# A change to a kernel

A Trainium2 kernel in raw Bass. Each change is traced through the code before it is run; then its result is given, and at the end why.

## The inputs

From the reference program:

~~~python
kernel_name = 'mk_conv_attn_hybrid_d2_conv_nhwc256_r2_506969'
~~~

The reference program's inputs, by name, type and shape:

~~~text
x: float32 [8, 32, 25, 128]
L0_conv_W_in: float32 [512, 128]
L0_conv_conv_w: float32 [256, 4]
L0_conv_conv_b: float32 [256]
L0_conv_W_xproj: float32 [48, 256]
L0_conv_W_dt: float32 [256, 16]
L0_conv_b_dt: float32 [256]
L0_conv_A_log: float32 [256, 16]
L0_conv_D_skip: float32 [256]
L0_conv_W_out: float32 [128, 256]
L0_conv_ln_w: float32 [128]
L1_attn_W: float32 [128, 384]
L1_attn_proj_w: float32 [128, 128]
L1_attn_proj_b: float32 [128]
L1_ffn_Wr: float32 [128, 8]
L1_ffn_br: float32 [8]
L1_ffn_W1: float32 [8, 128, 256]
L1_ffn_b1: float32 [8, 256]
L1_ffn_W2: float32 [8, 256, 128]
L1_ffn_b2: float32 [8, 128]
L1_ffn_gamma: float32 [128]
L1_ffn_beta: float32 [128]
~~~

## The kernel

This version passes the check below. Parts that the changes do not touch are left out, as marked.

~~~python
import concourse.bass as bass
from concourse import mybir
from contextlib import ExitStack
class Signal:
    def __init__(self, sem, per_turn, primed=0):
        self.sem = sem
        self.per_turn = per_turn
        self.primed = primed
    def at(self, turn, k):
        return turn * self.per_turn + k + self.primed
class Order:
    def __init__(self, sem, per_turn):
        self.sem = sem
        self.per_turn = per_turn
        self.count = 0
    def after(self, engine, turn, ins):
        self.count += 1
        ins.then_inc(self.sem, 1)
        engine.wait_ge(self.sem, turn * self.per_turn + self.count)
def mamba_attention_moe(nc, x, w_in_t, conv_w, conv_b, w_xp_t, w_dt_t, b_dt, a_log, d_skip, w_out_t,
# ... lines 21 to 27 left out
    B, T, J, C = x.shape
    TOK = T * J
    P = 128
# ... lines 31 to 36 left out
    H = 8
    HD = C // H
    NE, _, F = w1.shape
    FC = F // P
    TOPK = 2
    TT = 100
    NT = TOK // TT
    HALF = TOK // 2
    ST = [(k * P, min(P, TOK - k * P)) for k in range((TOK + P - 1) // P)]
    NST = len(ST)
    BANK = 512
# ... lines 48 to 50 left out
    Q_PARTS = [0, 0, 1, 1, 0, 2]
    K_PARTS = [0, 1, 0, 1, 2, 0]
    KST = len(Q_PARTS) * HD
# ... lines 54 to 56 left out
    out_v = out.rearrange("n t j c -> n (t j) c").rearrange("n (k p) c -> n p k c", p=TT)
    ctx = ExitStack()
    with ctx:
        def sb(name, shape, dt=f32):
            return ctx.enter_context(nc.sbuf_tensor(name, shape, dt))
        def sem(name):
            return ctx.enter_context(nc.semaphore(name))
        def sig(name, per_turn=1):
            return Signal(sem(name), per_turn)
        freed = []
        def freeing(name, per_turn=1):
            freed.append(Signal(sem(name), per_turn, primed=1))
            return freed[-1]
# ... lines 70 to 82 left out
        w_r_sb = sb("w_r_sb", [P, NE])
        b_r_sb = sb("b_r_sb", [1, NE])
# ... lines 85 to 90 stand in the diff
        pick_c = sb("pick_c", [C_ROWS, NS, P], bf16)
        x_mean = sb("x_mean", [P, B])
        def by_chunk(name):
            return sb(name, [P, NC_, TOK])
        x_tok = sb("x_tok", [TT, NT, C])
# ... lines 96 to 101 left out
        xnT = sb("xnT", [P, TOK])
        conv_acc, z_act, xc, dt_sb, sp_e, sp_l = map(by_chunk, ("conv_acc", "z_act", "xc", "dt_sb", "sp_e", "sp_l"))
# ... lines 104 to 110 stand in the diff
        hst = sb("hst", [P, 2, TOK])
        g = sb("g", [P, 2, TOK])
        x_sum = sb("x_sum", [TT, NT, C])
        rms_v = sb("rms_v", [TT, 3, NT])
        def over(tile, size, rows=P, **dims):
            spec = " ".join(dims)
            return tile[0:rows, :, :].rearrange("p a b -> p (a b)")[:, 0:size].rearrange(f"p ({spec}) -> p {spec}", **dims)
        sq = over(sp_e, NT * C, rows=TT, k=NT, c=C)
        o_rms = over(z_act, NT * C, rows=TT, k=NT, c=C)
        def norm_tiles(name):
            return {k: sb(f"{name}_{k}", [TT, a, NT]) if k != "stats" else sb(f"{name}_{k}", [TT, NT, a])
                    for k, a in (("stats", 6), ("mv", 3), ("r", 2))}
# ... lines 123 to 142 stand in the diff
        oT = part_rest
        o_tok_v = o_tok[:, :, :, :].rearrange("p h i d -> p h (i d)")
# ... lines 145 to 157 stand in the diff
        top_w = sb("top_w", [B, 4])
        w_diag = sb("w_diag", [B, B, TOPK])
        w_all = sb("w_all", [P, B * TOPK])
        idx = sb("idx", [1, B * TOPK], u32)
        PS = ctx.enter_context(nc.psum_tensor("PS", [P, 8 * BANK], f32))
        def bank(b, cols=BANK):
            return PS[:, b * BANK:b * BANK + cols]
        def wide(b):
            return PS[:, b * BANK:b * BANK + TOK]
        def halves(b):
            return PS[:, b * BANK:(b + 2) * BANK].rearrange("p (a t) -> p a t", a=2)[:, :, 0:HALF]
# ... lines 169 to 175 stand in the diff
        fT_dram = nc.dram_tensor("fT_dram", (B, P, TOK), f32).ap()
        top_dram = nc.dram_tensor("top_dram", (B, TOPK), u32).ap()
# ... lines 178 to 203 left out
        sp_ln = sig("sp_ln")
        dt_ready = sig("dt_ready")
        u_ready = sig("u_ready")
        c_ready = sig("c_ready")
        NSTEP = NC_ * NS
        b_in = [sig(f"b_in{k}", 16 * NSTEP // NBB) for k in range(NBB)]
        dbu_ready = sig("dbu_ready", NSTEP)
        dA_ready = sig("dA_ready", NSTEP)
        scan_done = sig("scan_done", NSTEP)
        cb_up = sig("cb_up", NSTEP)
        g_ready = sig("g_ready", NSTEP)
        y_up = sig("y_up", NSTEP)
# ... lines 216 to 232 left out
        NSTK = 2 * len(Q_PARTS)
        stacks_in = sig("stacks_in", 16 * NSTK)
# ... lines 235 to 249 stand in the diff
        oT_up = sig("oT_up")
        oT_ready = sig("oT_ready")
        proj_up = sig("proj_up")
        t2_ready = freeing("t2_ready")
# ... lines 254 to 266 left out
        top_ready = sem("top_ready")
        top_moved = sem("top_moved")
# ... lines 269 to 300 stand in the diff
            return acc, kt, q, 4 * (acc // 2) + q, (acc % 2) * HALF
        NW = [0]
        @block.sync
        def _(sp):
            def load(dst, src):
                NW[0] += 16
                sp.dma_start(dst, src).then_inc(weights_in, 16)
# ... lines 308 to 328 left out
            def turn(n, m):
# ... lines 330 to 340 left out
                if n is not None:
# ... lines 342 to 345 left out
                    sp.dma_start(fT_dram[bass.ds(n, 1)].rearrange("o p f -> (o p) f"), fT[:, :]).then_inc(f_out.sem, 16)
# ... lines 347 to 349 left out
            turn(B - 1, None)
            sp.wait_ge(top_ready, 1)
            sp.dma_start(top_dram, top_i[:, 0:TOPK]).then_inc(top_moved, 16)
            sp.wait_ge(top_moved, 16)
# ... lines 354 to 376 stand in the diff
            nc.gpsimd.memset(w_dt_sb[:, :], 0.0).then_inc(weights_set, 1)
            nc.gpsimd.memset(ones[:, :], 1.0)
            nc.gpsimd.memset(neg_half[:, :], -0.5)
            pool_order.after(pool, 0, nc.gpsimd.memset(ident[:, :], 0.0))
# ... lines 381 to 390 left out
            def rsqrt(out_, in_):
                return nc.gpsimd.tensor_tensor(out_, in_, neg_half[0:in_.shape[0], 0:in_.shape[1]], ALU.pow)
            def turn(n, m):
                if m is not None:
# ... lines 395 to 404 left out
                    rsqrt(rms_v[:, 2, :], rms_v[:, 1, :]).then_inc(rms_ready.sem, 1)
                if n is not None:
                    pool.wait_ge(ln2_var.sem, ln2_var.at(n, 1))
                    rsqrt(norm2["r"][:, 1, :], norm2["r"][:, 0, :]).then_inc(ln2_std.sem, 1)
                if m is not None:
                    pool.wait_ge(ln1_var.sem, ln1_var.at(m, 1))
                    rsqrt(norm1["r"][:, 1, :], norm1["r"][:, 0, :]).then_inc(ln1_std.sem, 1)
            turn(None, 0)
# ... lines 413 to 430 stand in the diff
            act_order.after(act, 0, nc.scalar.activation(a_sb[:, :, :], a_sb[:, :, :], ACT.Exp))
            nc.scalar.mul(a_sb[:, :, :], a_sb[:, :, :], -1.0).then_inc(a_exp, 1)
# ... lines 433 to 437 left out
            def turn(n, m):
# ... lines 439 to 458 left out
                if m is not None:
# ... lines 460 to 473 left out
                    nc.scalar.activation(sp_l[:, :, :], sp_e[:, :, :], ACT.Ln, bias=1.0).then_inc(sp_ln.sem, 1)
                    act.wait_ge(dt_ready.sem, dt_ready.at(m, 1))
                for i in range(NSTEP):
                    if m is not None:
                        ck, s = divmod(i, NS)
                        if i >= 2:
                            act.wait_ge(scan_done.sem, scan_done.at(m, i - 1))
                        nc.scalar.activation(dA[:, i % 2, :].rearrange("p (j t) -> p j t", t=T)[:, :, 1:T],
# ... lines 482 to 499 stand in the diff
                    act.wait_ge(out_up.sem, out_up.at(m, 1))
                    nc.scalar.activation(sq[:, :, :], tokens(2), ACT.Square).then_inc(rms_sq.sem, 1)
                if n is not None:
                    act.wait_ge(oT_up.sem, oT_up.at(n, 1))
                    nc.scalar.copy(oT[:, :].rearrange("p (a t) -> p a t", a=2), halves(4)).then_inc(oT_ready.sem, 1)
# ... lines 505 to 507 left out
                if m is not None:
                    act.wait_ge(ln1T_up.sem, ln1T_up.at(m, 1))
                    nc.scalar.copy(lnT[:, :].rearrange("p (a t) -> p a t", a=2), halves(0)).then_inc(ln1T_ready.sem, 1)
# ... lines 511 to 513 left out
            turn(B - 1, None)
            for i in range(3):
# ... lines 516 to 542 stand in the diff
                dve_order_rt.after(dve, 0, nc.vector.tensor_tensor(
                    pick_c[:, :, :], pick_c[:, :, :],
                    ident[0:C_ROWS, 32 * q:32 * q + NS].unsqueeze(2).to_broadcast([C_ROWS, NS, P]), ALU.add))
            nc.vector.memset(w_diag[:, :, :], 0.0).then_inc(consts_dve, 1)
            dve.wait_ge(weights_in, NW[0])
            def norm_stats(then, tiles, src, eps):
                stats, mv, r = tiles["stats"], tiles["mv"], tiles["r"]
                for k in range(NT):
                    last = nc.vector.bn_stats(stats[:, k, :], src[:, k, :])
                then(last)
                even_m, even_m2, odd_m, odd_m2 = (stats[:, :, c] for c in (1, 2, 4, 5))
                nc.vector.tensor_tensor(mv[:, 0, :], even_m, odd_m, ALU.add)
                nc.vector.tensor_tensor(mv[:, 1, :], even_m, odd_m, ALU.subtract)
                then(nc.vector.tensor_tensor(mv[:, 2, :], even_m2, odd_m2, ALU.add))
                nc.vector.tensor_scalar(mv[:, 0, :], mv[:, 0, :], 0.5, None, ALU.mult)
                nc.vector.scalar_tensor_tensor(mv[:, 1, :], mv[:, 1, :], 0.25, mv[:, 1, :], ALU.mult, ALU.mult)
                then(nc.vector.tensor_scalar(mv[:, 2, :], mv[:, 2, :], 1.0 / C, eps, ALU.mult, ALU.add))
                return nc.vector.tensor_tensor(r[:, 0, :], mv[:, 2, :], mv[:, 1, :], ALU.add)
            def norm_apply(tiles, src, dst):
                for k in range(NT):
                    last = nc.vector.tensor_scalar(dst[:, k, :], src[:, k, :], tiles["mv"][:, 0, k:k + 1],
                                                   tiles["r"][:, 1, k:k + 1], ALU.subtract, ALU.mult)
                return last
            def turn(n, m):
# ... lines 567 to 570 left out
                def athen(ins):
                    dve_order_a.after(dve, n, ins)
# ... lines 573 to 598 left out
                if m is not None:
# ... lines 600 to 602 left out
                    for ck in range(NC_):
# ... lines 604 to 607 left out
                        for back in range(1, TAPS):
                            ins = nc.vector.scalar_tensor_tensor(
# ... lines 610 to 635 left out
                for i in range(NSTEP):
                    if m is not None:
# ... lines 638 to 646 left out
                        nc.vector.tensor_tensor(g[:, i % 2, :], hst[:, i % 2, :], wide(2), ALU.mult).then_inc(g_ready.sem, 1)
                    if n is not None:
                        for j in max_share(i):
                            kt, h = divmod(j, H)
                            rows = ST[kt][1]
# ... lines 652 to 667 stand in the diff
                        dve.wait_ge(y_up.sem, y_up.at(m, i + 1))
                        mthen(nc.vector.scalar_tensor_tensor(xc[:, ck, :], xc[:, ck, :], d_skip_sb[:, ck:ck + 1], wide(0),
                                                             ALU.mult, ALU.add))
                        nc.vector.tensor_tensor(conv_acc[:, ck, :].rearrange("p (t j) -> p j t", j=J),
                                                xc[:, ck, :].rearrange("p (j t) -> p j t", j=J),
# ... lines 673 to 679 stand in the diff
                    mthen(nc.vector.reduce_sum(rms_v[:, 0, :], sq[:, :, :], X))
                    nc.vector.tensor_scalar(rms_v[:, 1, :], rms_v[:, 0, :], 1.0 / C, 1e-6, ALU.mult, ALU.add).then_inc(ms_ready.sem, 1)
                if n is not None:
                    dve.wait_ge(oTok_up.sem, oTok_up.at(n, 1))
                    for b in range(4):
                        src = PS[0:TT, (4 + b) * BANK:(5 + b) * BANK].rearrange("p (k d) -> p k d", d=32)
                        last = nc.vector.reciprocal(o_rec[:, 16 * b:16 * (b + 1)], src[:, :, HD])
                    athen(last)
                    for b in range(4):
                        src = PS[0:TT, (4 + b) * BANK:(5 + b) * BANK].rearrange("p (k d) -> p k d", d=32)
                        rec = o_rec[:, 16 * b:16 * (b + 1)].unsqueeze(2).to_broadcast([TT, 16, HD])
                        last = nc.vector.tensor_tensor(o_tok[:, :, 2 * b:2 * b + 2, :].rearrange("p h i d -> p i h d"),
# ... lines 692 to 754 left out
            for k in range(TOPK):
                last = nc.vector.tensor_scalar(w_diag[:, :, k], ident[0:B, 0:B], top_w[:, 2 + k:3 + k], None, ALU.mult)
            last.then_inc(w_diag_ready, 1)
# ... lines 758 to 785 stand in the diff
            pe.wait_ge(consts_pool, 1)
            pe.wait_ge(consts_dve, 1)
            pe.wait_ge(weights_in, NW[0])
            def channel_major(src, b):
                for k in range(NT):
                    a, o = divmod(k * TT, HALF)
                    last = nc.tensor.transpose(PS[:, (b + a) * BANK + o:(b + a) * BANK + o + TT], src[:, k, :], ident[0:TT, 0:TT])
                return last
            def over_spans(b, lhsT, rhs, start=True, stop=True):
                for at, width in SPANS:
                    last = nc.tensor.matmul(PS[:, b * BANK + at:b * BANK + at + width], lhsT, rhs[:, at:at + width],
                                            start=start, stop=stop)
                return last
            def turn(n, m):
# ... lines 800 to 805 left out
                def max_scores(j):
                    kt, h = divmod(j, H)
                    at, rows = ST[kt]
# ... lines 809 to 811 left out
                    if j >= 2:
                        pe.wait_ge(smax_read.sem, smax_read.at(n, j - 1))
                    b = 4 + 2 * (j % 2)
                    for o, width in SPANS:
# ... lines 816 to 829 stand in the diff
                    if j == 0:
                        pe.wait_ge(max_in.sem, max_in.at(n, 16 * 3))
                    if j >= 2:
                        pe.wait_ge(probs_ready.sem, probs_ready.at(n, j - 1))
                    nc.tensor.matmul(bank(4 + j % 2, HALF)[0:rows], k_stack[:, h, at:at + rows],
                                     q_stack[:, h, q0:q0 + HALF], start=True, stop=True).then_inc(s_up.sem, 1)
                if n is not None:
                    pe.wait_ge(ln1T_ready.sem, ln1T_ready.at(n, 1))
                    pe.wait_ge(mean_read.sem, mean_read.at(n, 0))
                    over_spans(4, w_qkv_sb[:, 0:C], lnT).then_inc(q_up.sem, 1)
                    over_spans(6, w_qkv_sb[:, C:2 * C], lnT).then_inc(k_up.sem, 1)
# ... lines 841 to 854 left out
                if m is not None:
# ... lines 856 to 867 left out
                    for at, width in SPANS:
                        for ck in range(NC_):
                            last = nc.tensor.matmul(PS[:, at:at + width], w_xp_sb[:, ck, :],
# ... lines 871 to 878 left out
                for i in range(NSTEP):
                    if m is not None:
                        if i >= 1:
                            pe.wait_ge(g_ready.sem, g_ready.at(m, i))
                        over_spans(2, pick_c[:, i % NS, :], c_parts).then_inc(cb_up.sem, 1)
                        if i >= 1:
                            sum_states(i - 1)
# ... lines 886 to 904 stand in the diff
                    pe.wait_ge(o_copied.sem, o_copied.at(n, 4))
                    for k in range(NT):
                        for gr in range(2):
                            o = 4 * BANK + k * 2 * P + gr * P
                            last = nc.tensor.transpose(PS[0:TT, o:o + P], o_raw[:, gr, k:TOK:NT], ident[:, :])
                    last.then_inc(oTok_up.sem, 1)
                if m is not None:
                    pe.wait_ge(y_ready.sem, y_ready.at(m, NC_))
                    for k in range(NT):
                        for ck in range(NC_):
                            last = nc.tensor.matmul(PS[0:TT, 2 * BANK + k * C:2 * BANK + (k + 1) * C], conv_acc[:, ck, k * TT:(k + 1) * TT],
                                                    w_out_sb[:, ck, :], start=(ck == 0), stop=(ck == NC_ - 1))
                    last.then_inc(out_up.sem, 1)
                if n is not None:
# ... lines 919 to 928 left out
                    for k in range(NT):
                        last = nc.tensor.matmul(bank(6, 1), f_tok[:, k, :], ones[0:TT, 0:1], start=(k == 0), stop=(k == NT - 1))
# ... lines 931 to 938 left out
            pe.wait_ge(mean_read.sem, mean_read.at(B, 0))
            nc.tensor.matmul(PS[0:B, 0:NE], x_mean[:, :], w_r_sb[:, :], start=True, stop=False)
            nc.tensor.matmul(PS[0:B, 0:NE], ones[0:1, 0:B], b_r_sb[:, :], start=False, stop=True).then_inc(logits_up, 1)
            pe.wait_ge(routed, 1)
            nc.tensor.matmul(PS[0:B, BANK:BANK + NE], ones[0:B, 0:B], rt[:, 3, :], start=True, stop=True).then_inc(loads_up, 1)
            pe.wait_ge(w_diag_ready, 1)
# ... lines 945 to 967 stand in the diff
          'L1_ffn_gamma', 'L1_ffn_beta']
_TRANSPOSED = ('L0_conv_W_in', 'L0_conv_W_xproj', 'L0_conv_W_dt', 'L0_conv_W_out')
_BY_PARTITION = ('L0_conv_conv_b', 'L0_conv_b_dt', 'L0_conv_D_skip', 'L1_ffn_b1')
def kernel(**inputs):
# ... lines 972 to 977 left out
    for name in _NAMES:
# ... lines 979 to 985 left out
        args.append(nc.dram_tensor(f"in_{name}", a.shape, _mybir.dt.from_np(a.dtype), kind="ExternalInput").ap())
# ... lines 987 to 991 left out
~~~

## The check

Each version is built for the chip and then run in the instruction-level simulator with its race detector on. The run must end, and the outputs must be finite and agree with the reference within bounds. A version can fail by a data race, a semaphore race, a deadlock, NaN or inf, wrong values, a read of memory that it has not written, or a refusal by the build. The simulator fills memory that was never written with NaN and refuses most reads of bytes that still belong to an earlier tile.

## Change 1, to the kernel above

~~~diff
--- before.py
+++ after.py
@@ -85,6 +85,7 @@
         gamma_sb = sb("gamma_sb", [TT, C])
         beta_sb = sb("beta_sb", [TT, C])
         ident = sb("ident", [P, P])
+        ident_bf = sb("ident_bf", [P, P], bf16)
         group_avg = sb("group_avg", [P, P])
         ones = sb("ones", [P, P])
         neg_half = sb("neg_half", [P, NT])
@@ -104,7 +105,7 @@
         xd = sb("xd", [P, TOK])
         c_mid = sb("c_mid", [C_ROWS, TOK], bf16)
         c_parts = sb("c_parts", [C_ROWS, TOK], bf16)
-        NBB = 4
+        NBB = 3
         b_all = sb("b_all", [P, NBB, TOK])
         dbu = sb("dbu", [P, 2, TOK])
         dA = sb("dA", [P, 2, TOK])
@@ -123,20 +124,21 @@
         norm1 = norm_tiles("norm1")
         norm2 = norm_tiles("norm2")
         t1 = sb("t1", [TT, NT, C])
-        ln1_tok = sb("ln1_tok", [TT, NT, C])
+        ln1_tok = over(sp_l, NT * C, rows=TT, k=NT, c=C)
         lnT = sb("lnT", [P, TOK])
         q_part = sb("q_part", [P, 3, TOK], bf16)
         k_part = sb("k_part", [P, 3, TOK], bf16)
         part_rest = sb("part_rest", [P, TOK])
         c_rest = part_rest[0:C_ROWS, :]
         v_ext = sb("v_ext", [P, NST, H, 32])
-        NPROB = 4
+        NPROB = 8
         probs = sb("probs", [P, NPROB, HALF])
         q_stack = sb("q_stack", [KST + 3, H, TOK], bf16)
         k_stack = sb("k_stack", [KST + 3, H, TOK], bf16)
         q_max = sb("q_max", [P, NST, H])
-        m_row = sb("m_row", [H, TOK])
-        m_part = sb("m_part", [H, 3, TOK], bf16)
+        q_max_rest = sb("q_max_rest", [P, NST, H])
+        q_max_parts = sb("q_max_parts", [P, NST, H, 3], bf16)
+        m_rows = sb("m_rows", [H * 3, TOK], bf16)
         o_raw = sb("o_raw", [P, 2, TOK])
         o_rec = sb("o_rec", [TT, NT * H])
         o_tok = sb("o_tok", [TT, H, NT, HD])
@@ -145,13 +147,21 @@
         t2 = sb("t2", [TT, NT, C])
         f_tok = sb("f_tok", [TT, NT, C])
         fT = sb("fT", [P, TOK])
-        w1_e = over(conv_acc, TOPK * F, k=TOPK, f=F)
-        w2_e = over(dt_sb, TOPK * F, k=TOPK, a=FC, c=C)
-        w2_s = over(xc, TOPK * F, k=TOPK, a=FC, c=C)
-        hidden = [over(t, 2 * TOK, a=2, t=TOK)[:, i, :] for t in (sp_e, sp_l) for i in range(2)]
-        b1_e = sb("b1_e", [P, TOPK, FC])
-        b2_e = sb("b2_e", [1, TOPK, C])
-        b2_s = sb("b2_s", [1, C])
+        def pair(tile, size, rows=P, **dims):
+            both = over(tile, 2 * size, rows, z=2, **{"s": size})
+            spec = " ".join(dims)
+            return [both[:, z, :].rearrange(f"p ({spec}) -> p {spec}", **dims) for z in range(2)]
+        w1_e = pair(conv_acc, TOPK * F, k=TOPK, f=F)
+        w2_e = pair(dt_sb, TOPK * F, k=TOPK, a=FC, c=C)
+        w2_s = pair(xc, TOPK * F, k=TOPK, a=FC, c=C)
+        fT_e = [dbu[:, z, :] for z in range(2)]
+        hidden = [[t[:, i, :] for t in tiles for i in range(2)] for tiles in ((dA, hst), (g, sp_e))]
+        f_e = pair(probs, NT * C, rows=TT, k=NT, c=C)
+        t2_e = pair(b_all, NT * C, rows=TT, k=NT, c=C)
+        fin_e = [x_tok, x_sum]
+        b1_e = [sb(f"b1_e{z}", [P, TOPK, FC]) for z in range(2)]
+        b2_e = [sb(f"b2_e{z}", [1, TOPK, C]) for z in range(2)]
+        b2_s = [sb(f"b2_s{z}", [1, C]) for z in range(2)]
         rt = sb("rt", [NE, 16, NE])
         top_v = sb("top_v", [B, 8])
         top_i = sb("top_i", [B, 8], u32)
@@ -169,7 +179,6 @@
         def tokens(b):
             return PS[0:TT, b * BANK:(b + 2) * BANK].rearrange("p (k c) -> p k c", c=C)
         parts_dram = nc.dram_tensor("parts_dram", (2, P, 3, TOK), bf16).ap()
-        max_dram = nc.dram_tensor("max_dram", (H, 3, TOK), bf16).ap()
         b_dram = nc.dram_tensor("b_dram", (NS, TOK), f32).ap()
         t2_dram = nc.dram_tensor("t2_dram", (B, TT, NT * C), f32).ap()
         f_dram = nc.dram_tensor("f_dram", (B, TT, NT * C), f32).ap()
@@ -235,15 +244,15 @@
         NMAX = NST * H
         smax_up = sig("smax_up", NMAX)
         smax_read = sig("smax_read", NMAX)
+        max_split = sig("max_split")
         maxT_up = sig("maxT_up")
-        m_parts = sig("m_parts")
-        max_out = sig("max_out", 16)
-        max_in = sig("max_in", 16 * 3)
+        m_rows_ready = sig("m_rows_ready")
+        max_in = sig("max_in", 16 * H)
         NUNIT = 2 * 2 * NST * 4
         PER_ACC = NST * 4
         s_up = sig("s_up", NUNIT)
         probs_ready = sig("probs_ready", NUNIT)
-        pv_up = sig("pv_up", NUNIT)
+        pv_up = sig("pv_up", NUNIT // 4)
         o_copied = sig("o_copied", 4)
         oTok_up = sig("oTok_up")
         o_tok_ready = sig("o_tok_ready")
@@ -269,32 +278,39 @@
         w_diag_ready = sem("w_diag_ready")
         w_all_up = sem("w_all_up")
         w_all_ready = sem("w_all_ready")
-        e_w1_in = sig("e_w1_in", 16 * (2 * TOPK + 1))
-        e_w2_in = sig("e_w2_in", 16 * 2 * TOPK)
-        e_res_in = sig("e_res_in", 16 * 2)
-        e_w2_scaled = freeing("e_w2_scaled")
-        h_up = sig("h_up", TOPK * FC)
-        h_ready = freeing("h_ready", TOPK * FC)
-        y_e_up = freeing("y_e_up")
-        res_read = freeing("res_read")
-        lnf_var = sig("lnf_var")
-        lnf_std = sig("lnf_std")
-        lnf_ready = sig("lnf_ready")
-        fin_ready = freeing("fin_ready")
-        out_stored = freeing("out_stored", 16)
+        def sigs(name, per_turn=1):
+            return [sig(f"{name}{z}", per_turn) for z in range(2)]
+        def freeings(name, per_turn=1):
+            return [freeing(f"{name}{z}", per_turn) for z in range(2)]
+        e_w1_in = sigs("e_w1_in", 16 * (2 * TOPK + 1))
+        e_w2_in = sigs("e_w2_in", 16 * 2 * TOPK)
+        e_res_in = sigs("e_res_in", 16 * 2)
+        e_w2_scaled = freeings("e_w2_scaled")
+        h_up = sigs("h_up", TOPK * FC)
+        h_ready = freeings("h_ready", TOPK * FC)
+        y_e_up = freeings("y_e_up")
+        res_read = freeings("res_read")
+        lnf_var = sigs("lnf_var")
+        lnf_std = sigs("lnf_std")
+        lnf_ready = sigs("lnf_ready")
+        gamma_read = freeings("gamma_read")
+        fin_ready = freeings("fin_ready")
+        out_stored = freeings("out_stored", 16)
         dve_order_m = Order(sem("dve_order_m"), 26)
-        dve_order_a = Order(sem("dve_order_a"), 12)
+        dve_order_a = Order(sem("dve_order_a"), 11)
         dve_order_rt = Order(sem("dve_order_rt"), 0)
-        dve_order_e = Order(sem("dve_order_e"), 5)
+        dve_order_e = Order(sem("dve_order_e"), 10)
         act_order = Order(sem("act_order"), 0)
         pool_order = Order(sem("pool_order"), 0)
         pool_order_e = Order(sem("pool_order_e"), 2)
         block = ctx.enter_context(nc.Block())
+        MAX_STEPS = 12
+        UNIT_FROM = MAX_STEPS + 2
         def max_share(i):
-            return range(i * 2 * NMAX // NSTEP, min((i + 1) * 2 * NMAX // NSTEP, NMAX))
+            return range(i * NMAX // MAX_STEPS, (i + 1) * NMAX // MAX_STEPS) if i < MAX_STEPS else range(0)
         def unit_share(i):
-            j = i - NSTEP // 2
-            return range(j * 2 * NUNIT // NSTEP, (j + 1) * 2 * NUNIT // NSTEP) if j >= 0 else range(0)
+            j, steps = i - UNIT_FROM, NSTEP - UNIT_FROM
+            return range(j * NUNIT // steps, (j + 1) * NUNIT // steps) if j >= 0 else range(0)
         def unit(i):
             acc, rest = divmod(i, PER_ACC)
             kt, q = divmod(rest, 4)
@@ -354,23 +370,24 @@
             sp.dma_start(idx[:, :], top_dram.rearrange("(o b) k -> o (b k)", o=1)).then_inc(top_moved, 16)
             sp.wait_ge(top_moved, 32)
             sp.wait_ge(f_out.sem, f_out.at(B, 0))
-            with nc.sync.Fori(0, B) as n:
-                sp.wait_ge(h_ready.sem, h_ready.at(n, 0))
-                sp.dma_start(fT[:, :], fT_dram[bass.ds(n, 1)].rearrange("o p f -> (o p) f")).then_inc(e_w1_in.sem, 16)
-                experts = []
-                for k in range(TOPK):
-                    e = nc.sync.value_load(idx[0:1, bass.ds(n * TOPK + k, 1)], min_val=0, max_val=NE - 1)
-                    experts.append(e)
-                    sp.dma_start(w1_e[:, k, :], w1[bass.ds(e, 1)].rearrange("o d f -> (o d) f")).then_inc(e_w1_in.sem, 16)
-                    sp.dma_start(b1_e[:, k, :], b1[bass.ds(e, 1)].rearrange("o p c -> (o p) c")).then_inc(e_w1_in.sem, 16)
-                sp.wait_ge(e_w2_scaled.sem, e_w2_scaled.at(n, 0))
-                for k, e in enumerate(experts):
-                    sp.dma_start(w2_e[:, k, :, :], w2[bass.ds(e, 1)].rearrange("o (c p) d -> (o p) c d", p=P)).then_inc(e_w2_in.sem, 16)
-                    sp.dma_start(b2_e[:, k, :], b2[bass.ds(e, 1)]).then_inc(e_w2_in.sem, 16)
-                sp.wait_ge(res_read.sem, res_read.at(n, 0))
-                sp.dma_start(f_tok[:, :, :].rearrange("p k c -> p (k c)"), f_dram[bass.ds(n, 1)].rearrange("o p f -> (o p) f")).then_inc(e_res_in.sem, 16)
-                sp.wait_ge(fin_ready.sem, fin_ready.at(n, 0))
-                sp.dma_start(t2[:, :, :].rearrange("p k c -> p (k c)"), t2_dram[bass.ds(n, 1)].rearrange("o p f -> (o p) f")).then_inc(e_res_in.sem, 16)
+            with nc.sync.Fori(0, B // 2) as n:
+                for z in range(2):
+                    bt = n * 2 + z
+                    sp.wait_ge(h_ready[z].sem, h_ready[z].at(n, 0))
+                    sp.dma_start(fT_e[z], fT_dram[bass.ds(bt, 1)].rearrange("o p f -> (o p) f")).then_inc(e_w1_in[z].sem, 16)
+                    experts = []
+                    for k in range(TOPK):
+                        e = nc.sync.value_load(idx[0:1, bass.ds(bt * TOPK + k, 1)], min_val=0, max_val=NE - 1)
+                        experts.append(e)
+                        sp.dma_start(w1_e[z][:, k, :], w1[bass.ds(e, 1)].rearrange("o d f -> (o d) f")).then_inc(e_w1_in[z].sem, 16)
+                        sp.dma_start(b1_e[z][:, k, :], b1[bass.ds(e, 1)].rearrange("o p c -> (o p) c")).then_inc(e_w1_in[z].sem, 16)
+                    sp.wait_ge(e_w2_scaled[z].sem, e_w2_scaled[z].at(n, 0))
+                    for k, e in enumerate(experts):
+                        sp.dma_start(w2_e[z][:, k, :, :], w2[bass.ds(e, 1)].rearrange("o (c p) d -> (o p) c d", p=P)).then_inc(e_w2_in[z].sem, 16)
+                        sp.dma_start(b2_e[z][:, k, :], b2[bass.ds(e, 1)]).then_inc(e_w2_in[z].sem, 16)
+                    sp.wait_ge(fin_ready[z].sem, fin_ready[z].at(n, 0))
+                    sp.dma_start(f_e[z].rearrange("p k c -> p (k c)"), f_dram[bass.ds(bt, 1)].rearrange("o p f -> (o p) f")).then_inc(e_res_in[z].sem, 16)
+                    sp.dma_start(t2_e[z].rearrange("p k c -> p (k c)"), t2_dram[bass.ds(bt, 1)].rearrange("o p f -> (o p) f")).then_inc(e_res_in[z].sem, 16)
         @block.gpsimd
         def _(pool):
             nc.gpsimd.memset(w_xp_sb[:, :, :], 0.0)
@@ -413,18 +430,21 @@
             with nc.gpsimd.Fori(0, B - 1) as n:
                 turn(n, n + 1)
             turn(B - 1, None)
-            with nc.gpsimd.Fori(0, B) as n:
-                pool.wait_ge(lnf_var.sem, lnf_var.at(n, 1))
-                rsqrt(norm1["r"][:, 1, :], norm1["r"][:, 0, :]).then_inc(lnf_std.sem, 1)
-                pool.wait_ge(lnf_ready.sem, lnf_ready.at(n, 1))
-                pool.wait_ge(out_stored.sem, out_stored.at(n, 0))
+            with nc.gpsimd.Fori(0, B // 2) as n:
                 pool_order_e.count = 0
-                pool_order_e.after(pool, n, nc.gpsimd.tensor_tensor(
-                    o_rms[:, :, :], ln1_tok[:, :, :], gamma_sb[:, :].unsqueeze(1).to_broadcast([TT, NT, C]), ALU.mult))
-                pool_order_e.after(pool, n, nc.gpsimd.tensor_tensor(
-                    o_rms[:, :, :], o_rms[:, :, :], beta_sb[:, :].unsqueeze(1).to_broadcast([TT, NT, C]), ALU.add))
-                pool.wait_ge(e_res_in.sem, e_res_in.at(n, 32))
-                nc.gpsimd.tensor_tensor(o_rms[:, :, :], o_rms[:, :, :], t2[:, :, :], ALU.add).then_inc(fin_ready.sem, 1)
+                for z in range(2):
+                    pool.wait_ge(lnf_var[z].sem, lnf_var[z].at(n, 1))
+                    rsqrt(norm1["r"][:, 1, :], norm1["r"][:, 0, :]).then_inc(lnf_std[z].sem, 1)
+                    fin = fin_e[z][:, :, :]
+                    pool.wait_ge(lnf_ready[z].sem, lnf_ready[z].at(n, 1))
+                    pool.wait_ge(out_stored[z].sem, out_stored[z].at(n, 0))
+                    nc.gpsimd.tensor_tensor(fin, ln1_tok, gamma_sb[:, :].unsqueeze(1).to_broadcast([TT, NT, C]),
+                                            ALU.mult).then_inc(gamma_read[z].sem, 1)
+                    pool.wait_ge(gamma_read[z].sem, gamma_read[z].at(n, 1))
+                    pool_order_e.after(pool, n, nc.gpsimd.tensor_tensor(
+                        fin, fin, beta_sb[:, :].unsqueeze(1).to_broadcast([TT, NT, C]), ALU.add))
+                    pool.wait_ge(e_res_in[z].sem, e_res_in[z].at(n, 32))
+                    nc.gpsimd.tensor_tensor(fin, fin, t2_e[z], ALU.add).then_inc(fin_ready[z].sem, 1)
         @block.scalar
         def _(act):
             act.wait_ge(weights_in, NW[0])
@@ -482,18 +502,17 @@
                                              dt_sb[:, ck, :].rearrange("p (j t) -> p j t", t=T)[:, :, 1:T],
                                              ACT.Exp, scale=a_sb[:, ck, s:s + 1]).then_inc(dA_ready.sem, 1)
                     if n is not None:
-                        if i == NSTEP // 2 - 1:
-                            act.wait_ge(m_parts.sem, m_parts.at(n, 1))
-                            act.dma_start(max_dram, m_part[:, :, :]).then_inc(max_out.sem, 16)
-                            act.wait_ge(max_out.sem, max_out.at(n, 16))
-                            for a in range(3):
-                                act.dma_start(q_stack[KST + a:KST + a + 1, :, :],
-                                              max_dram[:, a, :].rearrange("(o h) t -> o h t", o=1)).then_inc(max_in.sem, 16)
+                        if i == MAX_STEPS:
+                            act.wait_ge(maxT_up.sem, maxT_up.at(n, 1))
+                            nc.scalar.copy(m_rows[:, :], PS[0:3 * H, 4 * BANK:4 * BANK + TOK]).then_inc(m_rows_ready.sem, 1)
+                            act.wait_ge(m_rows_ready.sem, m_rows_ready.at(n, 1))
+                            for h in range(H):
+                                act.dma_start(q_stack[KST:KST + 3, h, :], m_rows[3 * h:3 * (h + 1), :]).then_inc(max_in.sem, 16)
                         for j in unit_share(i):
                             rows = ST[unit(j)[1]][1]
                             act.wait_ge(s_up.sem, s_up.at(n, j + 1))
-                            if j >= NPROB:
-                                act.wait_ge(pv_up.sem, pv_up.at(n, j - NPROB + 1))
+                            if j >= NPROB and j % 4 == 0:
+                                act.wait_ge(pv_up.sem, pv_up.at(n, (j - NPROB) // 4 + 1))
                             nc.scalar.activation(probs[0:rows, j % NPROB, :], bank(4 + j % 2, HALF)[0:rows], ACT.Exp,
                                                  scale=ATT_SCALE).then_inc(probs_ready.sem, 1)
                 if m is not None:
@@ -516,27 +535,34 @@
                 act.wait_ge(rt_ready, i + 1)
                 src, dst = [(rt[:, 1, :], rt[:, 2, :]), (rt[:, 5, :], rt[:, 6, :]), (top_w[:, 0:1], top_w[:, 1:2])][i]
                 nc.scalar.activation(dst, src, ACT.Exp).then_inc(rt_exp, 1)
-            with nc.scalar.Fori(0, B) as n:
-                act.wait_ge(e_w1_in.sem, e_w1_in.at(n, e_w1_in.per_turn))
-                act.wait_ge(y_e_up.sem, y_e_up.at(n, 0))
-                for i in range(TOPK * FC):
-                    k, fc = divmod(i, FC)
-                    act.wait_ge(h_up.sem, h_up.at(n, i + 1))
-                    nc.scalar.activation(hidden[i], wide(2 * (i % 2)), ACT.Gelu, bias=b1_e[:, k, fc:fc + 1]).then_inc(h_ready.sem, 1)
-                act.wait_ge(fin_ready.sem, fin_ready.at(n, 1))
-                act.dma_start(out_v[bass.ds(n, 1)].rearrange("o p k c -> (o p) k c"), o_rms[:, :, :]).then_inc(out_stored.sem, 16)
-            act.wait_ge(out_stored.sem, out_stored.at(B, 0))
+            with nc.scalar.Fori(0, B // 2) as n:
+                for z in range(2):
+                    act.wait_ge(e_w1_in[z].sem, e_w1_in[z].at(n, e_w1_in[z].per_turn))
+                    act.wait_ge(y_e_up[z].sem, y_e_up[z].at(n, 0))
+                    for i in range(TOPK * FC):
+                        k, fc = divmod(i, FC)
+                        act.wait_ge(h_up[z].sem, h_up[z].at(n, i + 1))
+                        nc.scalar.activation(hidden[z][i], wide(2 * (i % 2)), ACT.Gelu, bias=b1_e[z][:, k, fc:fc + 1]).then_inc(h_ready[z].sem, 1)
+                    if z == 1:
+                        act.wait_ge(fin_ready[0].sem, fin_ready[0].at(n, 1))
+                        act.dma_start(out_v[bass.ds(n * 2, 1)].rearrange("o p k c -> (o p) k c"), fin_e[0][:, :, :]).then_inc(out_stored[0].sem, 16)
+                act.wait_ge(fin_ready[1].sem, fin_ready[1].at(n, 1))
+                act.dma_start(out_v[bass.ds(n * 2 + 1, 1)].rearrange("o p k c -> (o p) k c"), fin_e[1][:, :, :]).then_inc(out_stored[1].sem, 16)
+            for z in range(2):
+                act.wait_ge(out_stored[z].sem, out_stored[z].at(B // 2, 0))
         @block.vector
         def _(dve):
             for signal in freed:
                 dve.sem_inc(signal.sem, 1)
             nc.vector.memset(dA[:, :, :], 0.0)
             nc.vector.memset(probs[:, :, :], 0.0)
+            nc.vector.memset(q_max[:, :, :], 0.0)
             nc.vector.memset(k_stack[KST:KST + 3, :, :], 1.0)
             nc.vector.memset(v_ext[:, 0:NST - 1, :, :], 1.0)
             dve_order_rt.after(dve, 0, nc.vector.memset(v_ext[:, NST - 1, :, :], 0.0))
             nc.vector.memset(v_ext[0:ST[-1][1], NST - 1, :, :], 1.0)
             dve.wait_ge(consts_pool, 1)
+            nc.vector.tensor_copy(ident_bf[:, :], ident[:, :])
             dve_order_rt.after(dve, 0, nc.vector.tensor_copy(
                 pick_c[:, :, :], ident[0:C_ROWS, 0:NS].unsqueeze(2).to_broadcast([C_ROWS, NS, P])))
             for q in range(1, 3):
@@ -652,16 +678,16 @@
                             dve.wait_ge(smax_up.sem, smax_up.at(n, j + 1))
                             nc.vector.tensor_reduce(q_max[0:rows, kt, h:h + 1], wide(4 + 2 * (j % 2))[0:rows], axis=X,
                                                     op=ALU.max, negate=True).then_inc(smax_read.sem, 1)
-                        if i == NSTEP // 2 - 1:
-                            dve.wait_ge(maxT_up.sem, maxT_up.at(n, 1))
-                            athen(nc.vector.tensor_copy(m_row[:, :], PS[0:H, 4 * BANK:4 * BANK + TOK]))
-                            athen(nc.vector.tensor_copy(m_part[:, 0, :], m_row[:, :]))
-                            athen(nc.vector.tensor_tensor(m_row[:, :], m_row[:, :], m_part[:, 0, :], ALU.subtract))
-                            athen(nc.vector.tensor_copy(m_part[:, 1, :], m_row[:, :]))
-                            nc.vector.tensor_tensor(m_part[:, 2, :], m_row[:, :], m_part[:, 1, :], ALU.subtract).then_inc(m_parts.sem, 1)
+                        if i == MAX_STEPS - 1:
+                            dve.wait_ge(smax_read.sem, smax_read.at(n, NMAX))
+                            athen(nc.vector.tensor_copy(q_max_parts[:, :, :, 0], q_max[:, :, :]))
+                            athen(nc.vector.tensor_tensor(q_max_rest[:, :, :], q_max[:, :, :], q_max_parts[:, :, :, 0], ALU.subtract))
+                            athen(nc.vector.tensor_copy(q_max_parts[:, :, :, 1], q_max_rest[:, :, :]))
+                            nc.vector.tensor_tensor(q_max_parts[:, :, :, 2], q_max_rest[:, :, :], q_max_parts[:, :, :, 1],
+                                                    ALU.subtract).then_inc(max_split.sem, 1)
                         for acc in range(4):
-                            if i == min(NSTEP // 2 + (acc + 1) * NSTEP // 8, NSTEP - 1) and acc < 3:
-                                dve.wait_ge(pv_up.sem, pv_up.at(n, (acc + 1) * PER_ACC))
+                            if (acc + 1) * PER_ACC + 1 in unit_share(i - 1):
+                                dve.wait_ge(pv_up.sem, pv_up.at(n, (acc + 1) * PER_ACC // 4))
                                 nc.vector.tensor_copy(o_raw[:, acc // 2, (acc % 2) * HALF:(acc % 2 + 1) * HALF],
                                                       bank(6 + acc % 2, HALF)).then_inc(o_copied.sem, 1)
                     if m is not None and s == NS - 1:
@@ -673,7 +699,7 @@
                                                 z_act[:, ck, :].rearrange("p (j t) -> p j t", j=J),
                                                 ALU.mult).then_inc(y_ready.sem, 1)
                 if n is not None:
-                    dve.wait_ge(pv_up.sem, pv_up.at(n, 4 * PER_ACC))
+                    dve.wait_ge(pv_up.sem, pv_up.at(n, PER_ACC))
                     nc.vector.tensor_copy(o_raw[:, 1, HALF:TOK], bank(7, HALF)).then_inc(o_copied.sem, 1)
                 if m is not None:
                     dve.wait_ge(rms_sq.sem, rms_sq.at(m, 1))
@@ -758,28 +784,30 @@
             dve.wait_ge(w_all_up, 1)
             nc.vector.tensor_copy(w_all[:, :], bank(2, B * TOPK)).then_inc(w_all_ready, 1)
             dve.wait_ge(w_all_ready, 1)
-            with nc.vector.Fori(0, B) as n:
+            with nc.vector.Fori(0, B // 2) as n:
                 dve_order_e.count = 0
                 def ethen(ins):
                     dve_order_e.after(dve, n, ins)
-                dve.wait_ge(e_w2_in.sem, e_w2_in.at(n, e_w2_in.per_turn))
-                dve.wait_ge(y_e_up.sem, y_e_up.at(n, 0))
-                ethen(nc.vector.tensor_scalar(b2_s[:, :], b2_e[:, 0, :], w_all[0:1, bass.ds(n * TOPK, 1)], None, ALU.mult))
-                ethen(nc.vector.scalar_tensor_tensor(b2_s[:, :], b2_e[:, 1, :], w_all[0:1, bass.ds(n * TOPK + 1, 1)], b2_s[:, :],
-                                                     ALU.mult, ALU.add))
-                for k in range(TOPK):
-                    last = nc.vector.tensor_scalar(w2_s[:, k, :, :], w2_e[:, k, :, :], w_all[:, bass.ds(n * TOPK + k, 1)],
-                                                   None, ALU.mult)
-                last.then_inc(e_w2_scaled.sem, 1)
-                dve.wait_ge(e_res_in.sem, e_res_in.at(n, 32))
-                dve.wait_ge(y_e_up.sem, y_e_up.at(n, 1))
-                nc.vector.tensor_tensor(t1[:, :, :], f_tok[:, :, :], tokens(4), ALU.add).then_inc(res_read.sem, 1)
-                dve.wait_ge(res_read.sem, res_read.at(n, 1))
-                norm_stats(ethen, norm1, t1, 1e-5).then_inc(lnf_var.sem, 1)
-                dve.wait_ge(lnf_std.sem, lnf_std.at(n, 1))
-                dve.wait_ge(fin_ready.sem, fin_ready.at(n, 0))
-                norm_apply(norm1, t1, ln1_tok).then_inc(lnf_ready.sem, 1)
-                dve.wait_ge(lnf_ready.sem, lnf_ready.at(n, 1))
+                for z in range(2):
+                    weight = [bass.ds(n * 2 * TOPK + z * TOPK + k, 1) for k in range(TOPK)]
+                    dve.wait_ge(e_w2_in[z].sem, e_w2_in[z].at(n, e_w2_in[z].per_turn))
+                    dve.wait_ge(y_e_up[z].sem, y_e_up[z].at(n, 0))
+                    ethen(nc.vector.tensor_scalar(b2_s[z][:, :], b2_e[z][:, 0, :], w_all[0:1, weight[0]], None, ALU.mult))
+                    ethen(nc.vector.scalar_tensor_tensor(b2_s[z][:, :], b2_e[z][:, 1, :], w_all[0:1, weight[1]], b2_s[z][:, :],
+                                                         ALU.mult, ALU.add))
+                    for k in range(TOPK):
+                        last = nc.vector.tensor_scalar(w2_s[z][:, k, :, :], w2_e[z][:, k, :, :], w_all[:, weight[k]],
+                                                       None, ALU.mult)
+                    last.then_inc(e_w2_scaled[z].sem, 1)
+                    dve.wait_ge(e_res_in[z].sem, e_res_in[z].at(n, 32))
+                    dve.wait_ge(y_e_up[z].sem, y_e_up[z].at(n, 1))
+                    nc.vector.tensor_tensor(t1[:, :, :], f_e[z], tokens(4 + 2 * z), ALU.add).then_inc(res_read[z].sem, 1)
+                    dve.wait_ge(res_read[z].sem, res_read[z].at(n, 1))
+                    norm_stats(ethen, norm1, t1, 1e-5).then_inc(lnf_var[z].sem, 1)
+                    dve.wait_ge(lnf_std[z].sem, lnf_std[z].at(n, 1))
+                    dve.wait_ge(gamma_read[1 - z].sem, gamma_read[1 - z].at(n, z))
+                    norm_apply(norm1, t1, ln1_tok).then_inc(lnf_ready[z].sem, 1)
+                    dve.wait_ge(lnf_ready[z].sem, lnf_ready[z].at(n, 1))
             assert dve_order_e.count == dve_order_e.per_turn, dve_order_e.count
         @block.tensor
         def _(pe):
@@ -816,14 +844,17 @@
                         last = nc.tensor.matmul(PS[0:rows, b * BANK + o:b * BANK + o + width], q_stack[0:KST, h, at:at + rows],
                                                 k_stack[0:KST, h, o:o + width], start=True, stop=True)
                     last.then_inc(smax_up.sem, 1)
-                def times_v(j):
-                    acc, kt, q, h, _ = unit(j)
-                    pe.wait_ge(probs_ready.sem, probs_ready.at(n, j + 1))
-                    if acc >= 2 and j % PER_ACC == 0:
-                        pe.wait_ge(o_copied.sem, o_copied.at(n, acc - 1))
-                    nc.tensor.matmul(PS[32 * q:32 * (q + 1), (6 + acc % 2) * BANK:(6 + acc % 2) * BANK + HALF],
-                                     v_ext[:, kt, h, :], probs[:, j % NPROB, :],
-                                     start=(kt == 0), stop=(kt == NST - 1)).then_inc(pv_up.sem, 1)
+                def four_times_v(group):
+                    for j in range(4 * group, 4 * group + 4):
+                        acc, kt, q, h, _ = unit(j)
+                        if q == 0:
+                            pe.wait_ge(probs_ready.sem, probs_ready.at(n, j + 4))
+                            if acc >= 2 and kt == 0:
+                                pe.wait_ge(o_copied.sem, o_copied.at(n, acc - 1))
+                        last = nc.tensor.matmul(PS[32 * q:32 * (q + 1), (6 + acc % 2) * BANK:(6 + acc % 2) * BANK + HALF],
+                                                v_ext[:, kt, h, :], probs[:, j % NPROB, :],
+                                                start=(kt == 0), stop=(kt == NST - 1))
+                    last.then_inc(pv_up.sem, 1)
                 def scores(j):
                     _, kt, _, h, q0 = unit(j)
                     at, rows = ST[kt]
@@ -886,19 +917,19 @@
                     if n is not None:
                         for j in max_share(i):
                             max_scores(j)
-                        if i == NSTEP // 2 - 1:
-                            pe.wait_ge(smax_read.sem, smax_read.at(n, NMAX))
+                        if i == MAX_STEPS:
+                            pe.wait_ge(max_split.sem, max_split.at(n, 1))
                             for k, (at, rows) in enumerate(ST):
-                                last = nc.tensor.transpose(PS[0:H, 4 * BANK + at:4 * BANK + at + rows], q_max[0:rows, k, :],
-                                                           ident[0:rows, 0:rows])
+                                last = nc.tensor.matmul(PS[0:3 * H, 4 * BANK + at:4 * BANK + at + rows],
+                                                        q_max_parts[0:rows, k, :, :].rearrange("p h a -> p (h a)"),
+                                                        ident_bf[0:rows, 0:rows], start=True, stop=True)
                             last.then_inc(maxT_up.sem, 1)
                         for j in unit_share(i):
                             scores(j)
-                            if j >= 2:
-                                times_v(j - 2)
-                if n is not None:
-                    times_v(NUNIT - 2)
-                    times_v(NUNIT - 1)
+                            if j % 4 == 1 and j >= 4:
+                                four_times_v(j // 4 - 1)
+                if n is not None:
+                    four_times_v(NUNIT // 4 - 1)
                 if m is not None:
                     sum_states(NSTEP - 1)
                 if n is not None:
@@ -945,23 +976,24 @@
             nc.tensor.matmul(bank(2, B * TOPK), ones[0:B, :], w_diag[:, :, :].rearrange("p b k -> p (b k)"),
                              start=True, stop=True).then_inc(w_all_up, 1)
             pe.wait_ge(w_all_ready, 1)
-            with nc.tensor.Fori(0, B) as n:
-                pe.wait_ge(e_w1_in.sem, e_w1_in.at(n, e_w1_in.per_turn))
-                for i in range(TOPK * FC):
-                    k, fc = divmod(i, FC)
-                    if i >= 2:
-                        pe.wait_ge(h_ready.sem, h_ready.at(n, i - 1))
-                    over_spans(2 * (i % 2), w1_e[:, k, fc * P:(fc + 1) * P], fT).then_inc(h_up.sem, 1)
-                pe.wait_ge(h_ready.sem, h_ready.at(n, TOPK * FC))
-                pe.wait_ge(e_w2_scaled.sem, e_w2_scaled.at(n, 1))
-                pe.wait_ge(res_read.sem, res_read.at(n, 0))
-                for kt in range(NT):
-                    o = 4 * BANK + kt * C
+            with nc.tensor.Fori(0, B // 2) as n:
+                for z in range(2):
+                    pe.wait_ge(e_w1_in[z].sem, e_w1_in[z].at(n, e_w1_in[z].per_turn))
                     for i in range(TOPK * FC):
-                        nc.tensor.matmul(PS[0:TT, o:o + C], hidden[i][:, kt * TT:(kt + 1) * TT], w2_s[:, i // FC, i % FC, :],
-                                         start=(i == 0), stop=False)
-                    last = nc.tensor.matmul(PS[0:TT, o:o + C], ones[0:1, 0:TT], b2_s[:, :], start=False, stop=True)
-                last.then_inc(y_e_up.sem, 1)
+                        k, fc = divmod(i, FC)
+                        if i >= 2:
+                            pe.wait_ge(h_ready[z].sem, h_ready[z].at(n, i - 1))
+                        over_spans(2 * (i % 2), w1_e[z][:, k, fc * P:(fc + 1) * P], fT_e[z]).then_inc(h_up[z].sem, 1)
+                    pe.wait_ge(h_ready[z].sem, h_ready[z].at(n, TOPK * FC))
+                    pe.wait_ge(e_w2_scaled[z].sem, e_w2_scaled[z].at(n, 1))
+                    pe.wait_ge(res_read[z].sem, res_read[z].at(n, 0))
+                    for kt in range(NT):
+                        o = (4 + 2 * z) * BANK + kt * C
+                        for i in range(TOPK * FC):
+                            nc.tensor.matmul(PS[0:TT, o:o + C], hidden[z][i][:, kt * TT:(kt + 1) * TT], w2_s[z][:, i // FC, i % FC, :],
+                                             start=(i == 0), stop=False)
+                        last = nc.tensor.matmul(PS[0:TT, o:o + C], ones[0:1, 0:TT], b2_s[z][:, :], start=False, stop=True)
+                    last.then_inc(y_e_up[z].sem, 1)
 _NAMES = ['x', 'L0_conv_W_in', 'L0_conv_conv_w', 'L0_conv_conv_b', 'L0_conv_W_xproj', 'L0_conv_W_dt', 'L0_conv_b_dt',
           'L0_conv_A_log', 'L0_conv_D_skip', 'L0_conv_W_out', 'L0_conv_ln_w', 'L1_attn_W', 'L1_attn_proj_w',
           'L1_attn_proj_b', 'L1_ffn_Wr', 'L1_ffn_br', 'L1_ffn_W1', 'L1_ffn_b1', 'L1_ffn_W2', 'L1_ffn_b2',
~~~

### Trace

1. Hunks in order.
- `ident_bf` is a new bf16 identity.
- `NBB` goes 4 to 3, which shrinks `b_all`.
- `ln1_tok` becomes a view of `sp_l`. `NPROB` goes 4 to 8. `m_row` and `m_part` give way to `q_max_rest`, `q_max_parts` and `m_rows`.
- `pair` gives two views each of `conv_acc`, `dt_sb`, `xc`, `probs` and `b_all`. `fT_e` lies in `dbu`, `hidden` in `dA`, `hst`, `g` and `sp_e`, and `fin_e` in `x_tok` and `x_sum`.
- `max_dram` goes.
- `max_split` and `m_rows_ready` arrive, `max_in` has 16*H per turn, and `pv_up` has NUNIT//4.
- The expert signals are doubled, `gamma_read` is added, and the Order counts become 11 and 10.
- `max_share` and `unit_share` are rescheduled.
- The expert loops on all engines run B//2 trips of two.
- The max split, still on Vector, moves before the transpose, with a bf16 matmul and eight ACT DMAs.
- `four_times_v` groups the PV matmuls.

2. Sizes. `tokens` views two banks, 1024 columns, as (k c). The `o_rec` reciprocals fill 4*16 = NT*H = 64 columns, so with H = 8, NT = 8. Then TOK = 800, HALF = 400, C = 128, HD = 16, KST = 96, NST = 7, NMAX = 56, NUNIT = 112 and PER_ACC = 28. `hidden` takes `t[:, i, :]` for i in 0..1, giving four views, so TOPK*FC = 4. NC_ and NS are set in left-out lines. `o_rms` needs NC_ of at least 2, and the shapes fit an inner width of 2*C, which is NC_ = 2. With the usual NS = 16, NSTEP = 32. This is an inference.

3. Views. `pair` on `conv_acc` needs 2*512 = 1024 of 1600 elements. On `probs` it needs 2*1024 = 2048 of 8*400 = 3200. On `b_all` it needs 2048 of 3*800 = 2400. All fit.

4. `NBB = 3`. Which printed lines depend on it? `b_in = [sig(f"b_in{k}", 16 * NSTEP // NBB) for k in range(NBB)]`. With NBB 4 each ring semaphore gets 32/4 = 8 DMAs, or 128 per turn, which is exact. With NBB 3 the per-turn figure is 16*32//3 = 512//3 = 170. That is not a multiple of 16. Steps 0,3,...,30 give slot 0 eleven loads, 176. Slot 1 has 1,4,...,31, also 176. Slot 2 has 2,5,...,29, ten loads, 160.

5. Does the mismatch matter? `Signal.at` is `turn * self.per_turn + k + self.primed`. In turn 0 the base is 0 and every wait is exact. In turn 1 the base is 170. The first load of slot 0 brings 176 to 192, and the wait for 170+16 = 186 passes once most of that load has counted. For slot 2, turn 0 leaves 160 and the first load of turn 1 brings 176, which is below 186. Only a second load, step 5, would reach 192. Step 5 reuses the slot of step 2, so it has to follow the consumer of step 2, and that consumer is the one waiting for 186. The loader and consumer lines are left out; any ring using `b_in[i % 3].at(m, ...)` with slot reuse closes this cycle. The DMA page says only the full 16 means landed. Turn 1 is reached in `turn(0, 1)`, at step 2.

6. Max path. `q_max_parts` is [P, 7, 8, 3], and "p h a -> p (h a)" gives 24 columns, so PSUM row 3h+a. The transpose is bf16 by bf16 against `ident_bf`, giving fp32 in banks 4 and 5. The row blocks at 128k do not cross column 512. `m_rows[3*h:3*(h+1), :]` to `q_stack[KST:KST+3, h, :]` matches. `q_max` is memset to 0 first, so the unused rows of the last block are written before the split reads them.

7. Who waits for those DMAs? ACT issues eight, each `then_inc(max_in.sem, 16)`, 128 per turn. The consumer in `scores` is unchanged: `pe.wait_ge(max_in.sem, max_in.at(n, 16 * 3))`. It is released at 48 of 128. The DMA page warns that DMAs on one queue are not ordered and that a shared semaphore can be filled by other transfers. So the matmul of `q_stack[:, h, ...]` for any head can run with its three max rows still being written. This second fault is met at step 14 of `turn(0, 1)`, the first unit step.

8. PV groups. `unit_share` covers 112 units in 18 steps. Step 14 takes j = 0..5, and at j = 5 `four_times_v(0)` waits for `probs_ready` 4. ACT at j = 8 waits for `pv_up` 1, which is given at j = 5; at j = 12 it waits for 2, given at j = 9. Eight slots suffice. The last group, 27, follows the loop. `o_copied` for acc 0 is placed where unit 29 was in the previous share. There PE at j = 29 issues group 6, the last of acc 0 (28/4 = 7 groups). That is consistent.

9. Order counts. In the attention turn the split has three `athen` where four stood, so 12 becomes 11. In the expert loop, two bias steps plus three in `norm_stats` make 5 per z, so 10. Pool has one `after` per z, so 2. All agree.

10. Expert loop. PE writes banks 4-5 for z = 0 and 6-7 for z = 1, and Vector reads `tokens(4 + 2 * z)`. `res_read[z]` guards reuse. `ln1_tok` is shared by both z: Vector waits `gamma_read[1 - z].at(n, z)`, which for z = 0 is the previous pair's z = 1 and for z = 1 is this pair's z = 0. `f_e` and `t2_e` are reloaded only after `fin_ready[z].at(n, 0)`, the later of their readers. The ACT store of `fin_e[0]` waits `fin_ready[0]`, and Pool needs only the previous pair's `out_stored[0]`. No cycle appears here. The new signals made by `freeings` are primed, because `freeings` appends to `freed`.

11. `ln1_tok` over `sp_l`: before the next Ln writes `sp_l`, ACT has waited `ln1T_up`, which follows PE's reads. Other readers are in left-out lines.

12. Weighing. Two faults stand. The early release of `max_in` is certain from the printed lines but lies at step 14 of `turn(0, 1)`. The `b_in` count, if NSTEP is 32, stops step 2 of the same turn, so PE never reaches the scores. The forecast is a hang. If NSTEP were a multiple of 3, the early release of `max_in` would be met instead.

Verdict before the run: it deadlocks (chance of passing: 4 in 100).

### Result

The version failed with a semaphore race.

~~~text
SemaphoreRace: Pool (I-599) waits for semaphore $130 b_in0 >= 186, which can be met part-way through SP (I-161) (incremented it to 192): on hardware the wait may pass before all of it has landed.
~~~

## Trying a fix

Step 5 found this: on `b_in0`, 186 is 170 plus 16, while SP's first load of turn 1 raises 176 to 192. `NBB = 3` set it off; 4 divides evenly and restores the passing ring. Step 7's stale `16 * 3` is mended to `16 * H` too.

~~~diff
--- before.py
+++ after.py
@@ -106,5 +106,5 @@
         c_mid = sb("c_mid", [C_ROWS, TOK], bf16)
         c_parts = sb("c_parts", [C_ROWS, TOK], bf16)
-        NBB = 3
+        NBB = 4
         b_all = sb("b_all", [P, NBB, TOK])
         dbu = sb("dbu", [P, 2, TOK])
@@ -860,5 +860,5 @@
                     at, rows = ST[kt]
                     if j == 0:
-                        pe.wait_ge(max_in.sem, max_in.at(n, 16 * 3))
+                        pe.wait_ge(max_in.sem, max_in.at(n, 16 * H))
                     if j >= 2:
                         pe.wait_ge(probs_ready.sem, probs_ready.at(n, j - 1))
~~~

Every `b_in` semaphore again gains 128 per turn, so each wait lands on a whole load, and PE sees all eight row copies. The larger `b_all` costs 3200 bytes per partition, yet the printed allocations still total less than before the change. The views of `b_all` fit. The remaining risk is a left-out reader of `ln1_tok` that overlaps the next write of `sp_l`, or a fault in the expert loop, which has not yet run. A pass is more likely than not. Chance of passing: 77 in 100.

The patched version passed the check.

The run confirms that the two lines together pass; the patched version was not run on a chip. The patch cures the `b_in` count and gives up one part of the change, the three-slot ring. The other place to mend was the `b_in` line, where counting each slot's own loads would make every turn's base exact with `NBB = 3`. The lines that load and reuse the slots are left out. The `max_in` line was not tested alone, so the run does not prove it was needed.

## Why change 1 failed

The rule comes from the DMA page of the Trainium skill: a DMA's data has landed only at its full 16. Before the change, 32 steps over four slots gave 128 a turn, so each turn's base was what the slot had received. On a chip the step could use part of an old `b_all` slot. Slot 2 would probably hang at its first load of turn 1 (not run).

The trace in hindsight. Step 5 went wrong. It noted that the wait "passes once most of that load has counted", and then put the failure on slot 2. It did not treat a wait met part-way through a DMA as a failure in itself, though it had cited that only the full 16 counts. Slot 0 is waited on at step 0 of `turn(0, 1)`, before slot 2 at step 2, so the check objects there first. Step 12 repeated the ranking and never listed the partial wait as a fault; the slot 2 shortfall itself is real arithmetic.

Step 2's NSTEP of 32, marked there as an inference, is confirmed by the 186. Step 7's fault, 48 awaited of 128 increments a turn, is in the failing version, but the run stopped before it. The patched version waits for `16 * H` and does not have it.

To carry over. When a ring of buffers changes depth, check that each slot's per-turn count equals the increments it really gets; where it does not, test the first wait of the second turn for a threshold inside a DMA's 16 before looking for hangs further on.
